# A change to a kernel

A Trainium2 kernel in raw Bass. Each change is traced through the code before it is run; then its result is given, and at the end why.

## The inputs

The reference program's inputs, by name, type and shape:

~~~text
L0_attn_hidden_states: float32 [1, 4096, 256]
L0_attn_position_embeddings: float32 [25, 256]
L0_attn_Wq: float32 [256, 256]
L0_attn_Wk: float32 [256, 256]
L0_attn_Wv: float32 [256, 256]
L0_attn_Wpost: float32 [256, 256]
L0_attn_Wrel: float32 [256, 256]
L0_attn_per_dim_scale: float32 [32]
L0_ffn_norm_weight: float32 [256]
L0_ffn_router_weight: float32 [8, 256]
L0_ffn_gate_up_weight: float32 [8, 1408, 256]
L0_ffn_down_weight: float32 [8, 256, 704]
L0_ffn_residual_alpha: float32 []
~~~

## The kernel

This version passes the check below. Parts that the changes do not touch are left out, as marked.

~~~python
from contextlib import ExitStack
import numpy as np
import concourse.bass as bass
from concourse import mybir
ALU = mybir.AluOpType
ACT = mybir.ActivationFunctionType
F32 = mybir.dt.float32
F32R = mybir.dt.float32r
I32 = mybir.dt.int32
AX_X = mybir.AxisListType.X
P = 128
T, D = 4096, 256
KD = D // P
H, DH = 8, 32
HM = 5
HC = P // DH
CHUNK, PAST = 12, 12
CTX = CHUNK + PAST
NPOS = CTX + 1
# ... lines 20 to 23 left out
GB = 9
GQ = GB * CHUNK
GK = GQ + PAST
NWIN = 3
NG = -(-(-(-T // CHUNK)) // GB)
# ... lines 29 to 33 left out
E, HID = 8, 704
TT = T // P
NB = (2 * T + E * (P - 1)) // P
NB_MIN = 2 * T // P
HALF = HID // 2
HCH = -(-HID // P)
HIDP = HCH * P
GU_COLS = KD * 2 * HID
WC = GU_COLS + HCH * D
NRING = 3
HI, LO = 0, 1
PASSES = ((HI, HI), (HI, LO), (LO, HI))
REST = HID - (HCH - 1) * P
NPC = 4
# ... lines 48 to 53 stand in the diff
TB = 8
# ... lines 55 to 72 stand in the diff
    c[:, C_ONE:C_ONE + P] = 1.0
    c[:, C_IOTA:C_IOTA + P] = p[None, :]
    blk = np.repeat(ORDER, CHUNK)
    before = blk[PAST:][None, :] - blk[:, None]
    c[:GK, C_MASK:C_MASK + GQ] = (before >= 0) & (before <= 1)
    c[:, C_TOK:C_TOK + TT] = P * np.arange(TT)[None, :] + p[:, None] + 1
    c[:, C_OOB] = OOB + 1 + p
    c[:, C_BLK:C_BLK + NB] = P * np.arange(NB)[None, :]
    c[:, C_EXP:C_EXP + E] = np.arange(E)[None, :]
    row = (blk + 1) * CHUNK + np.tile(np.arange(CHUNK), GB + 1)
    c[row, C_IN + np.arange(GK)] = 1.0
    c[np.arange(GK), C_OUT + np.roll(row, -PAST)] = 1.0
    key = np.arange(GK)
# ... lines 86 to 92 stand in the diff
            n = 4 * int(np.prod(shape[1:]))
            if at is None:
                at = cursor[0]
                cursor[0] += -(-n // 32) * 32
            return nc.alloc_sbuf_tensor_at(name, shape, dt, offset=at)
        def sem(name):
            return ctx.enter_context(nc.semaphore(name))
        psum = ctx.enter_context(nc.psum_tensor("psum", [P, 8, 512], F32))
        const = sb("const", [P, NC])
        att_w = sb("att_w", [P, 2, KD, D])
        WQ, WK = range(2)
        vp_w = sb("vp_w", [P, 2, 2, KD, D], F32R)
        WV, WP = range(2)
        rel_bd = sb("rel_bd", [P, KD, HC, NPOS])
        q_scale = sb("q_scale", [P, 8])
        gat_i = sb("gat_i", [P, NB], I32)
        sca_i = sb("sca_i", [P, NB], I32)
        slot_w = sb("slot_w", [P, NB])
        blk_slot = sb("blk_slot", [1, NB], I32)
# ... lines 112 to 133 stand in the diff
        sizes = dict(win=(NWIN + 1) * D, xnT=2 * KD * GK, qT=4 * KD * GQ, kT=4 * KD * GK, bd=2 * H * NPOS,
# ... lines 135 to 145 stand in the diff
        kT = at["kT"].rearrange("p (b k n) -> p b k n", b=4, k=KD)
        v1 = at["v1"].rearrange("p (b h n) -> p b h n", b=5, h=H)
        bd = at["bd"].rearrange("p (b n h) -> p b n h", b=2, h=H)
        spread = at["rep"].rearrange("p (b h n) -> p b h n", b=2, h=H)
        relT = at["relT"].rearrange("p (b k n) -> p b k n", b=2, k=KD)
        shifted = at["shb"].rearrange("p (b a n h) -> p b a n h", b=2, h=H, a=2)
        ex = at["ex"].rearrange("p (b h n) -> p b h n", b=2, h=H)
        o_sb = at["o"].rearrange("p (h n) -> p h n", h=H)
        res = at["res"].rearrange("p (b d) -> p b d", b=2)
        xv = sb("xv", [P, 2, KD, GK], F32R)
        oT_hi = sb("oT_hi", [P, KD, GK], F32R)
        oT_lo = sb("oT_lo", [P, KD, GK], F32R)
        xT = sb("xT", [P, 2, 2, KD, P], F32R, at=arena_at)
        hT = sb("hT", [P, 2, 2, HCH, P], F32R, at=arena_at + 4 * 4 * KD * P)
# ... lines 160 to 165 stand in the diff
        small = sb("small", [P, 8, TT])
        e8 = sb("e8", [P, 8, E])
        e8i = sb("e8i", [P, 3, E], I32)
        sl_i = sb("sl_i", [P, 4, TT], I32)
        al = sb("al", [P, 2])
        be = spare[0:1, 0:3, :].rearrange("p a n -> p (a n)")[:, 0:NB * E].rearrange("p (n e) -> p n e", e=E)
        bef = sb("bef", [1, 4, NB])
        rden = sb("rden", [P, H])
        tab = spare[:, 13, 0:3 * NB].rearrange("p (a n) -> p a n", n=NB)
# ... lines 175 to 187 stand in the diff
        s_vpw = sem("s_vpw")
        s_vph = sem("s_vph")
# ... lines 190 to 193 left out
        s_raw = [sem(f"s_raw{i}") for i in range(NST)]
        s_hi = sem("s_hi")
        s_spl = sem("s_spl")
        s_wst = [sem(f"s_wst{i}") for i in range(PCS)]
        s_w = sem("s_w")
        s_st = sem("s_st")
        s_rt = sem("s_rt")
# ... lines 201 to 210 stand in the diff
        s_ea = sem("s_ea")
        s_cnt = sem("s_cnt")
# ... lines 213 to 218 left out
        s_win = [sem(f"s_win{i}") for i in range(NWIN + 1)]
# ... lines 220 to 224 left out
        s_stok = sem("s_stok")
        s_t = sem("s_t")
        s_te = sem("s_te")
        s_q = sem("s_q")
# ... lines 229 to 239 left out
        s_ex = sem("s_ex")
# ... lines 241 to 253 left out
        s_g = [sem(f"s_g{i}") for i in range(NXG)]
        s_xt = sem("s_xt")
# ... lines 256 to 259 left out
        s_sg = sem("s_sg")
        s_h = sem("s_h")
# ... lines 262 to 268 left out
        TPS = 4
        S_R = TT // TPS + 1
        S_HOT = S_R + 5
        S_OH = S_R + 11
        NBAT = 2 * TT // TB
# ... lines 274 to 280 stand in the diff
            return min((g + 1) * GQ, T) - g * GQ
        def stores(g, b):
            return sum(i % 2 == b for i in range(g + 1))
# ... lines 284 to 296 stand in the diff
                eng.wait_ge(s_xn, t + 1)
            else:
                eng.wait_ge(s_xnd, t - XND + 1)
        def logit_tiles(s):
            return range(TPS * (s - 1), TPS * s) if 1 <= s and TPS * s <= TT else range(0)
# ... lines 302 to 314 stand in the diff
            while t0 < end:
                n = min(end, (t0 // P + 1) * P) - t0
                rows.append((t0 // P, t0 % P, t0 - (g * GQ - PAST), n))
                t0 += n
            return rows
        def windows(g):
            return sum(len(near_rows(i)) if i < NWIN else 1 for i in range(g + 1) if window(i) == window(g))
# ... lines 322 to 329 left out
        def _(sp):
            def load_part(i):
                first, last = PARTS[i]
                sp.dma_start(x_all[:, first:last, :], tile_rows(x, i)).then_inc(s_x[i], 16)
# ... lines 334 to 340 stand in the diff
            for i, w in enumerate((wv, wpost)):
                sp.dma_start(vp_raw[:, i, :, :], w.rearrange("(k p) e -> p k e", p=P)).then_inc(s_vpw, 16)
            load_part(2)
            sp.dma_start(pos_s[:, :, :], pos_t.rearrange("(k p) e -> p k e", p=P)).then_inc(s_rb, 16)
            sp.dma_start(wrel_s, wrel.rearrange("(k p) e -> p k e", p=P)).then_inc(s_rb, 16)
            sp.dma_start(rt_w[:, 0, :, :], router_t.rearrange("(k p) e -> p k e", p=P)).then_inc(s_small, 16)
            for k in range(KD):
                sp.dma_start(nwp[:, k:k + 1], norm_w[:, k * P:(k + 1) * P].rearrange("a p -> p a")).then_inc(s_small, 16)
            sp.dma_start(al[:, 0:1], alpha.to_broadcast([P, 1])).then_inc(s_small, 16)
            sp.wait_ge(s_ini, 6)
            for g in range(NWIN):
                for tile, first, row, n in near_rows(g):
                    sp.wait_ge(s_xn, tile + 1)
                    sp.dma_start(win[row:row + n, window(g), :], xn_all[first:first + n, tile, :]).then_inc(
# ... lines 355 to 357 left out
            def rows_stored(done, g):
                for i, (first, last) in enumerate(PARTS):
                    if max(g * GQ - PAST, 0) < last * P and (g + 1) * GQ > first * P:
                        sp.wait_ge(done[i], 16)
            def load_window(g):
                b = window(g)
                if b < NWIN:
                    sp.wait_ge(s_t, g - NWIN + 1)
# ... lines 366 to 372 stand in the diff
                sp.dma_start(xw[PAST:PAST + tokens(g), g % NXW, :], x[g * GQ:g * GQ + tokens(g), :]).then_inc(
                    s_xr[g % NXW], 16)
            def flat_out(g):
                sp.wait_ge(s_bde, g + 1)
                sp.dma_start(bd_d[g], bd[0:GQ, g % 2, :, :].rearrange("q n h -> q (n h)")).then_inc(s_bdw[g % 2], 16)
            def shift_in(g):
                b = g % 2
                sp.wait_ge(s_bdw[b], 16 * (g // 2 + 1))
                if g >= 2:
                    sp.wait_ge(s_rep, g - 1)
                src = bd_d[g].rearrange("(n c) f -> n (c f)", c=CHUNK)[:, 0:CHUNK * CTX * H].rearrange(
# ... lines 384 to 386 left out
                sp.dma_start(dst[0:r, 0:half], src[0:NODD, :, half:2 * half]).then_inc(s_band[b], 16)
                sp.dma_start(dst[0:r, half:2 * half], src[0:NODD, :, 0:half]).then_inc(s_band[b], 16)
                sp.dma_start(dst[r:GQ, :], src[NODD:GB]).then_inc(s_band[b], 16)
            def load_expert(e, i):
                sp.wait_ge(s_w, 1 + 16 * ((e - NRING) * LPE + i))
                half, cols = i // NPC, slice(i % NPC * PC, (i % NPC + 1) * PC)
                sp.dma_start(w_ring[:, e % NRING, half, cols].bitcast(F32), w_split[e, :, half, cols]).then_inc(s_w, 16)
            load_x(0)
            load_x(1)
            for s in range(NG + NSTEP):
# ... lines 397 to 402 left out
                if 5 <= s:
                    g = s - 5
                    sp.wait_ge(s_r2, g + 1)
                    sp.dma_start(out[g * GQ:g * GQ + tokens(g), :], res[PAST:PAST + tokens(g), g % 2, :]).then_inc(
# ... lines 407 to 409 left out
            sp.wait_ge(s_tab, 7)
            for i in range(PCS):
                sp.wait_ge(s_wst[i], 16 * split_stores(NSPL + i))
            for e in range(NRING, E):
                done = sp.value_load(first_blk[0:1, e - 2:e - 1], min_val=1, max_val=NB)
                sp.wait_ge(s_dn, done)
                for i in range(LPE):
                    load_expert(e, i)
            sp.wait_ge(s_w, 1 + 16 * (E - NRING) * LPE)
            for i in range(2):
# ... lines 420 to 428 stand in the diff
                pool.tensor_tensor(xw[0:GK, g % NXW, :], xw[0:GK, g % NXW, :], win[0:GK, window(g), :],
                                   ALU.add).then_inc(s_xs, 1)
            def split(n):
                e, cols = piece(n)
                hi, lo = w_ring[:, split_slot(e), HI, cols], w_ring[:, split_slot(e), LO, cols]
                pool.wait_ge(s_hi, n + 1)
                pool.tensor_tensor(lo, raw[:, n % NST, :], hi.bitcast(F32), ALU.subtract).then_inc(s_spl, 1)
                if e >= NRING:
                    pool.wait_ge(s_spl, n + 1)
                    pool.dma_start(w_split[e, :, :, cols], w_ring[:, split_slot(e), :, cols].bitcast(F32)).then_inc(
# ... lines 439 to 447 stand in the diff
            pool.memset(win[:, NWIN, :], 0.0).then_inc(s_ini, 1)
            pool.memset(v1[:, :, :, DH:HV], 1.0).then_inc(s_ini, 1)
            pool.memset(o_sb[:, :, :], 0.0).then_inc(s_ini, 1)
            pool.memset(spread[:, :, :, :], 0.0).then_inc(s_ini, 1)
            pool.memset(xw[:, :, :], 0.0).then_inc(s_ini, 1)
            pool.wait_ge(s_vph, 1)
            pool.tensor_tensor(vp_w[:, LO, :, :, :], vp_raw[:, :, :, :], vp_w[:, HI, :, :, :].bitcast(F32),
                               ALU.subtract).then_inc(s_vpl, 1)
# ... lines 456 to 462 stand in the diff
                if s < NG:
                    add_x(s)
                if 0 <= s - 3 < NG:
                    g = s - 3
                    pool.wait_ge(s_ex, g + 1)
# ... lines 468 to 477 stand in the diff
                pool.wait_ge(s_y, b + 1)
                pool.wait_ge(s_sc, 16 * b)
                pool.indirect_dma_start(
                    out=out, out_offset=bass.IndirectOffsetOnAxis(ap=sca_i[:, b:b + 1], axis=0),
                    in_=y[:, b % 2, :], in_offset=None, bounds_check=T - 1, oob_is_err=False,
# ... lines 483 to 494 left out
        def _(act):
            act.wait_ge(s_qs, 1)
            act.activation(q_scale[:, 3:4], q_scale[:, 2:3], ACT.Exp, scale=-1.0).then_inc(s_ea, 1)
            act.wait_ge(s_qs, 2)
            act.activation(q_scale[:, 5:6], q_scale[:, 4:5], ACT.Ln).then_inc(s_ea, 1)
            def deviation(i):
                first, last = CHUNKS[i]
                act.wait_ge(s_st, i + 1)
                act.activation(small[:, 0, first:last], small[:, 1, first:last], ACT.Sqrt).then_inc(s_sq, 1)
            def normalise(first, last):
                for t in range(first, last):
                    act.activation(xn_all[:, t, :], x_all[:, t, :], ACT.Identity, bias=small[:, 6, t:t + 1],
                                   scale=small[:, 2, t:t + 1]).then_inc(s_xn, 1)
            def store_xn(i):
                first, last = PARTS[i]
# ... lines 510 to 524 stand in the diff
            def normed_evac(t):
                act.wait_ge(s_nt, t + 1)
                if t >= 2:
                    act.wait_ge(s_lg, t - 1)
                act.activation(nrmT[:, t % 2, :, :], psum[:, 4, D:2 * D].rearrange("p (k n) -> p k n", k=KD),
# ... lines 530 to 542 stand in the diff
                act.activation(w_ring[:, split_slot(e), HI, cols], raw[:, n % NST, :], ACT.Copy).then_inc(s_hi, 1)
            for i in range(2):
                deviation(i)
                act.wait_ge(s_nb, i + 1)
# ... lines 547 to 550 left out
            def round_x(b):
                act.wait_ge(s_xt, b + 1)
# ... lines 553 to 556 left out
                for k in range(KD):
                    ins = act.activation(xT[:, b % 2, HI, k, :], psum[:, x_bank(b), k * P:(k + 1) * P], ACT.Copy,
                                         scale=nwp[:, k:k + 1])
                ins.then_inc(s_xte, 1)
            def evac_x(g):
# ... lines 562 to 566 left out
                act.activation(xnT[:, g % 2, :, :], turned, ACT.Copy).then_inc(s_te, 1)
            def repeat(g):
# ... lines 569 to 573 left out
                act.activation(spread[0:GQ, g % 2, :, 0:CTX],
                               shifted[0:GQ, g % 2, :, :, :].rearrange("p a n h -> p h (a n)"), ACT.Copy).then_inc(s_rep, 1)
            act.wait_ge(s_qs, 3)
# ... lines 577 to 584 stand in the diff
                    deviation(2)
                if s == 3:
# ... lines 587 to 589 left out
                if s == S_R + 1:
                    act.wait_ge(s_ra, 1)
                    act.activation(tile8(2), tile8(1), ACT.Exp).then_inc(s_ea, 1)
                if 0 <= s - 3 < NG:
                    g = s - 3
                    act.wait_ge(s_s, g + 1)
                    sc = psum[0:GK, 0:HC, 0:KD * GQ]
                    act.activation(sc, sc, ACT.Tanh, scale=1.0 / SOFTCAP).then_inc(s_th, 1)
                    act.wait_ge(s_th, g + 1)
                    if g >= 2:
# ... lines 600 to 605 stand in the diff
                    repeat(s - 2)
                if s < NG:
# ... lines 608 to 610 left out
                    if s >= 5:
# ... lines 612 to 623 stand in the diff
                        act.wait_ge(s_s, s - 3)
# ... lines 625 to 630 stand in the diff
                        load_raw(n)
# ... lines 632 to 639 stand in the diff
            def silu(b):
                act.wait_ge(s_gt, b + 1)
# ... lines 642 to 648 stand in the diff
                    act.wait_ge(s_dn, b - 1)
# ... lines 650 to 657 left out
        def _(dve):
# ... lines 659 to 663 left out
            def row(i, shape):
# ... lines 665 to 670 stand in the diff
            dve.wait_ge(s_ea, 1)
# ... lines 672 to 683 left out
            dve.tensor_scalar(q_scale[:, 0:1], q_scale[:, 6:7], float(Q_SCALE), None, ALU.mult).then_inc(s_qs, 1)
# ... lines 685 to 695 left out
            def spread_of(i):
# ... lines 697 to 700 left out
                dve.scalar_tensor_tensor(out=small[:, 6, c], in0=mean[:, c], scalar=-1.0, in1=small[:, 2, c],
                                         op0=ALU.mult, op1=ALU.mult).then_inc(s_nb, 1)
            def token_scale():
# ... lines 704 to 707 left out
                dve.reciprocal(s_tok[:, :], small[:, 3, :]).then_inc(s_stok, 1)
# ... lines 709 to 711 left out
            def layernorm(t):
                dve.tensor_scalar(xn_all[:, t, :], x_all[:, t, :], mean[:, t:t + 1], small[:, 2, t:t + 1],
                                  ALU.subtract, ALU.mult).then_inc(s_xnd, 1)
            dve.wait_ge(s_small, 16 * 4)
            dve.tensor_tensor(rt_w[:, 1, :, :], rt_w[:, 0, :, :],
                              nwp[:, :].rearrange("p (k a) -> p k a", a=1).to_broadcast([P, KD, E]),
                              ALU.mult).then_inc(s_rtw, 1)
# ... lines 719 to 723 left out
            def routing():
                dve.wait_ge(s_lg, TT)
                dve.wait_ge(s_stok, 1)
# ... lines 727 to 779 left out
                dve.tensor_scalar(in_use[:, 0:1], e8i[0:1, 1, E - 1:E], 7, None, ALU.logical_shift_right).then_inc(s_tab, 1)
                dve.tensor_scalar(in_use[:, 1:2], e8i[0:1, 1, E - 1:E], 3, None, ALU.logical_shift_right).then_inc(s_tab, 1)
# ... lines 782 to 807 left out
                dve.tensor_scalar(blk_load[:, :], bef[:, 3, :], 16.0 * LPE, 1.0, ALU.mult, ALU.add).then_inc(s_tab, 1)
# ... lines 809 to 816 left out
                for j in range(NBAT):
# ... lines 818 to 825 left out
                    dve.tensor_tensor(ohb[j % 2][:, :, 0, :], ohb[j % 2][:, :, 0, :],
                                      per(const[:, C_TOK + t:C_TOK + t + TB], NB), ALU.mult).then_inc(s_oh, 1)
                yield
                dve.wait_ge(s_inv, 2 * TT)
# ... lines 830 to 833 left out
                link(dve.tensor_scalar(tab[:, 2, :], tab[:, 0, :], 0.0, const[:, C_OOB:C_OOB + 1], ALU.is_equal,
                                       ALU.mult))
# ... lines 836 to 838 left out
            def hidden(b):
                dve.wait_ge(s_up, b + 1)
# ... lines 841 to 850 stand in the diff
                    ins = dve.scalar_tensor_tensor(out=xT[:, b % 2, LO, k, :], in0=psum[:, x_bank(b), k * P:(k + 1) * P],
                                                   scalar=nwp[:, k:k + 1], in1=xT[:, b % 2, HI, k, :].bitcast(F32),
                                                   op0=ALU.mult, op1=ALU.subtract)
                ins.then_inc(s_xtl, 1)
            route = routing()
            def rest_v(g):
                dve.wait_ge(s_te, g + 1)
# ... lines 858 to 860 left out
            for s in range(NG + NSTEP):
# ... lines 862 to 867 left out
                if 0 <= s - 4 < NG:
# ... lines 869 to 871 left out
                    dve.reciprocal(rden[0:GQ, :], pv[:, :, DH:HV].rearrange("p h n -> p (h n)")).then_inc(s_rc, 1)
# ... lines 873 to 875 left out
                    dve.tensor_tensor(o_sb[0:GQ, :, :], pv[:, :, 0:DH],
                                      rden[0:GQ, :].rearrange("p (h n) -> p h n", n=1).to_broadcast([GQ, H, DH]),
                                      ALU.mult).then_inc(s_o, 1)
                if 0 <= s - 3 < NG:
                    g = s - 3
                    dve.wait_ge(s_ex, g + 1)
                    dve.tensor_tensor(ex[0:GK, g % 2, HM:H, :], ex[0:GK, g % 2, HM:H, :],
                                      mask.rearrange("p (a n) -> p a n", a=1).to_broadcast([GK, H - HM, GQ]),
                                      ALU.mult).then_inc(s_mkd, 1)
# ... lines 885 to 901 left out
                if 0 <= s - 2 < NG:
# ... lines 903 to 906 left out
                    dve.tensor_copy(relT[:, g % 2, :, :],
                                    psum[:, 3, 0:KD * GQ].rearrange("p (k n) -> p k n", k=KD)).then_inc(s_rte, 1)
                if s + 1 < NG:
                    rest_v(s + 1)
                if s < NG:
# ... lines 912 to 914 left out
                    dve.tensor_scalar(kT[:, s % 4, :, :], psum[:, 1, 0:KD * GK].rearrange("p (k n) -> p k n", k=KD),
                                      float(K_SCALE), None, ALU.mult).then_inc(s_ke, 1)
# ... lines 917 to 919 left out
                    dve.tensor_copy(bd[0:GQ, s % 2, :, :],
                                    psum[0:GQ, 5, D:D + H * NPOS].rearrange("p (h n) -> p n h", h=H)).then_inc(s_bde, 1)
# ... lines 922 to 932 left out
            def rest_h(b):
# ... lines 934 to 938 left out
                dve.tensor_copy(hT[REST:P, b % 2, HI, HCH - 1, :],
                                hT[REST:P, b % 2, LO, HCH - 1, :].bitcast(F32)).then_inc(s_htb, 1)
            def weigh(b):
# ... lines 942 to 944 left out
                dve.tensor_scalar(y[:, b % 2, :], psum[:, 6, 0:D], slot_w[:, b:b + 1], None, ALU.mult).then_inc(s_y, 1)
# ... lines 946 to 951 left out
        @block.tensor
# ... lines 953 to 958 stand in the diff
                    pe.wait_ge(s_nte, u + 1)
                    if u == 0:
                        pe.wait_ge(s_rtw, 1)
                    for k in range(KD):
                        ins = mm(psum[:, 4, u * E:(u + 1) * E], nrmT[:, u % 2, k, :], rt_w[:, 1, k, :], k == 0, k == KD - 1)
                    ins.then_inc(s_lg, 1)
# ... lines 965 to 971 stand in the diff
                hot = spare[:, 12, :]
                mm(psum[:, 4, 0:TT * E], tri, hot, True, True).then_inc(s_cnt, 1)
                mm(psum[:, 4, TT * E:2 * TT * E], ones, hot, True, True).then_inc(s_cnt, 1)
# ... lines 975 to 980 left out
            def turn(g):
                pe.wait_ge(s_win[window(g)], 16 * windows(g))
                if g:
                    pe.wait_ge(s_te, g)
                    pe.wait_ge(s_xvl, g)
# ... lines 986 to 992 stand in the diff
                pe.wait_ge(s_g[b % NXG], 16 * (b // NXG + 1))
# ... lines 994 to 997 left out
                    pe.wait_ge(s_ve, NG)
# ... lines 999 to 1005 stand in the diff
                slots[b] = pe.value_load(blk_slot[0:1, b:b + 1], min_val=0, max_val=NRING - 1)
                pe.wait_ge(s_xtl, b + 1)
                for j in (0, 1, 2, 3) if b else (2, 3, 0, 1):
                    if b and j == 0:
                        pe.wait_ge(s_sg, b)
                    if b and j == 2:
                        pe.wait_ge(s_h, b)
                    if not b and j == 2:
                        pe.wait_ge(s_ex, NG)
                    for k in range(KD):
                        for px, pw in PASSES:
                            first = (k * 2 * HID) + j * HALF
# ... lines 1018 to 1025 left out
            def turn_h(b):
                pe.wait_ge(s_h, b + 1)
                if b:
# ... lines 1029 to 1036 stand in the diff
                pe.wait_ge(s_htb, b + 1)
                if b:
                    pe.wait_ge(s_y, b)
                slot = slots[b] if b < NB_MIN else pe.value_load(blk_slot[0:1, b:b + 1], min_val=0, max_val=NRING - 1)
                for c in range(HCH):
                    for ph, pw in PASSES if c < HCH - 1 else PASSES[:2]:
                        first = GU_COLS + c * D
# ... lines 1044 to 1047 left out
            def values(g):
                pe.wait_ge(s_mkd, g + 1)
                pe.wait_ge(s_ve, g + 1)
                if g:
                    pe.wait_ge(s_ote, g)
                for h in (*range(HM, H), *range(HM)):
                    if h == 0:
                        pe.wait_ge(s_mk, g + 1)
                    head = HC * (h % KD) + h // KD
                    ins = mm(psum[0:GQ, 6, head * HV:(head + 1) * HV], ex[0:GK, g % 2, h, :], v1[0:GK, g % 5, head, :],
                             True, True)
                ins.then_inc(s_pv, 1)
# ... lines 1060 to 1068 left out
            def scores(g):
                if g:
                    pe.wait_ge(s_ex, g)
                pe.wait_ge(s_qe, min(g + 3, NG))
                pe.wait_ge(s_rte, g + 1)
                pe.wait_ge(s_te, min(g + 4, NG))
# ... lines 1075 to 1080 left out
                for k in range(KD):
                    for i in range(HC):
                        r = slice(DH * i, DH * (i + 1))
                        ins = mm(psum[0:GK, i, k * GQ:(k + 1) * GQ], kT[r, g % 4, k, :], qT[r, g % 4, k, :], False, k == KD - 1)
                ins.then_inc(s_s, 1)
            def turn_biases(g):
                pe.wait_ge(s_rep, g + 1)
# ... lines 1088 to 1121 stand in the diff
                    pe.wait_ge(s_bde, s)
                    pe.wait_ge(s_ve, s)
                pe.wait_ge(s_xvl, s + 1)
                for k in range(KD):
                    for px, pw in PASSES:
                        ins = mm(psum[0:GK, 5, 0:D], xv[:, px, k, :], vp_w[:, pw, WV, k, :],
                                 k == 0 and (px, pw) == PASSES[0], k == KD - 1 and (px, pw) == PASSES[-1])
                ins.then_inc(s_v, 1)
            def biases(s):
                pe.wait_ge(s_qe, s + 1)
                pe.wait_ge(s_ve, s + 1)
                for k in range(KD):
# ... lines 1134 to 1140 stand in the diff
                for k in range(KD):
                    ins = mm(psum[:, 3, m * NPOS:(m + 1) * NPOS], wrel_s[:, k, m * P:(m + 1) * P], pos_s[:, k, :],
# ... lines 1143 to 1147 left out
            for s in range(NG + NSTEP):
                if s == NG + 3:
                    pe.wait_ge(s_spl, NSPL - 1)
                    gate_up(0)
# ... lines 1152 to 1157 stand in the diff
                if lt:
                    logits(lt[0])
                if s == S_R:
                    logits(TT)
                if 0 <= s - 4 < NG:
# ... lines 1163 to 1170 stand in the diff
                    turn_out(s - 4)
                if 0 <= s - 2 < NG:
                    turn_biases(s - 2)
# ... lines 1174 to 1182 stand in the diff
                    pe.wait_ge(s_qs, 3 + KD * HC)
                if s < NG:
# ... lines 1185 to 1191 stand in the diff
            pe.wait_ge(s_spl, NSPL)
            blocks = pe.value_load(in_use[0:1, 0:1], min_val=NB_MIN, max_val=NB)
# ... lines 1194 to 1204 left out
def kernel(**inputs):
# ... lines 1206 to 1211 left out
    arrays = {
# ... lines 1213 to 1219 left out
        "dim_scale": np.ascontiguousarray(arr("L0_attn_per_dim_scale").reshape(DH, 1)),
        "norm_w": np.ascontiguousarray(arr("L0_ffn_norm_weight").reshape(1, D)),
        "router_t": turned(arr("L0_ffn_router_weight"), 1, 0),
        "w_raw": weights(arr("L0_ffn_gate_up_weight"), arr("L0_ffn_down_weight")),
        "alpha": np.ascontiguousarray(arr("L0_ffn_residual_alpha").reshape(1, 1)),
        "const": constants(),
# ... lines 1226 to 1233 stand in the diff
    program(nc, *args)
    r = _run(nc, [{"in_" + n: a for n, a in arrays.items()}], core_ids=[0])
    return r.results[0]["out"].reshape(1, T, D)
~~~

## The check

Each version is built for the chip and then run in the instruction-level simulator with its race detector on. The run must end, and the outputs must be finite and agree with the reference within bounds. A version can fail by a data race, a semaphore race, a deadlock, NaN or inf, wrong values, a read of memory that it has not written, or a refusal by the build. The simulator fills memory that was never written with NaN and refuses most reads of bytes that still belong to an earlier tile. The race detector takes semaphore waits and drains, with what follows from them, as order. Queue order serves between TensorE's matmuls and transposes, except in the row-tile case below; on another engine it does not order a compute instruction's write after an earlier compute instruction's read, whatever the distance. It also counts as data races, when nothing orders them, two engines on one PSUM bank and 32-partition quadrant, reads included; two matmuls from different row tiles of one tiling mode into one bank and quadrant; and two Pool instructions in which different Q7 cores both read or both write the same 16 partitions, the cores being counted from each operand's start partition. A wait on an engine's compute instruction covers its earlier compute instructions. Most reads of SBUF or PSUM bytes last written under another tensor's name are refused, padding included.

## Change 1, to the kernel above

~~~diff
--- before.py
+++ after.py
@@ -48,6 +48,7 @@
 PC = WC // NPC
 NST = 4
 NXG = 5
+DX = D + 4
 NXW = 7
 LPE = 2 * NPC
 PCS = 2 * NPC
@@ -55,18 +56,19 @@
 NSTEP = 5
 OOB = 2 * T
 ALPHA_LO, ALPHA_HI = -0.5, 2.0
-C_ID, C_TRI, C_ONE, C_IOTA = 0, P, 2 * P, 3 * P
-C_MASK = 4 * P
+C_TRI, C_ONE, C_IOTA = 0, P, 2 * P
+C_MASK = 3 * P
 C_TOK = C_MASK + GQ
 C_OOB = C_TOK + TT
 C_BLK = C_OOB + 1
 C_EXP = C_BLK + NB
-C_IN = C_EXP + E
+C_REP = C_EXP + E
+NC = C_REP + GK
+C_ID = NC
+C_IN = C_ID + P
 C_OUT = C_IN + GK
-C_REP = C_OUT + GK
-NC = C_REP + GK
 def constants():
-    c = np.zeros((P, NC), np.float32)
+    c = np.zeros((P, C_OUT + GK), np.float32)
     p = np.arange(P)
     c[:, C_ID:C_ID + P] = np.eye(P)
     c[:, C_TRI:C_TRI + P] = p[:, None] < p[None, :]
@@ -86,7 +88,7 @@
     c[:, C_REP:C_REP + GK] = (p % DH)[:, None] == (key // HK * CHUNK + key % CHUNK)[None, :]
     return c
 def program(nc, x, pos_t, wq, wk, wv, wpost, wrel, dim_scale, norm_w, router_t, w_raw, alpha, const_d,
-            xn_d, nrm_d, bd_d, w_split, out):
+            xn_d, bd_d, w_split, out):
     with ExitStack() as ctx:
         cursor = [-(-nc.sbuf_base // 32) * 32]
         def sb(name, shape, dt=F32, at=None):
@@ -112,22 +114,28 @@
         blk_load = sb("blk_load", [1, NB], I32)
         first_blk = sb("first_blk", [1, E], I32)
         in_use = sb("in_use", [1, 2], I32)
-        xg = sb("xg", [P, NXG, D])
-        ident = const[:, C_ID:C_ID + P]
+        xg_at = cursor[0]
+        xg = sb("xg", [P, NXG, DX])
         tri = const[:, C_TRI:C_TRI + P]
         ones = const[:, C_ONE:C_ONE + P]
         iota = const[:, C_IOTA:C_IOTA + P]
         mask = const[0:GK, C_MASK:C_MASK + GQ]
         keys_of = const[:, C_REP:C_REP + GK]
-        perm_in = const[0:GK, C_IN:C_IN + GK]
-        perm_out = const[0:GK, C_OUT:C_OUT + GK]
+        turns = sb("turns", [P, P + 2 * GK], F32R)
+        xg_m = sb("xg_m", [P, NXG, DX], F32R, at=xg_at)
+        ident_m = turns[:, 0:P]
+        perm_in = turns[0:GK, P:P + GK]
+        perm_out = turns[0:GK, P + GK:P + 2 * GK]
         ring_at = cursor[0]
         w_ring = sb("w_ring", [P, NRING, 2, WC], F32R)
         raw_at = cursor[0]
         raw = sb("raw", [P, NST, PC])
+        turns_raw = sb("turns_raw", [P, P + 2 * GK], at=raw_at + 4 * 2 * KD * D * 4)
         vp_raw = sb("vp_raw", [P, 2, KD, D], at=raw_at)
         xn_all = sb("xn_all", [P, TT, D], at=ring_at)
+        xn_m = sb("xn_m", [P, TT, D], F32R, at=ring_at)
         x_all = sb("x_all", [P, TT, D], at=ring_at + 2 * 2 * WC * 4)
+        spare_at = cursor[0]
         spare = sb("spare", [P, 15, D])
         def tile8(i):
             return spare[:, i, :].rearrange("p (t e) -> p t e", e=E)
@@ -135,11 +143,16 @@
                      shb=2 * H * CTX, rep=2 * H * DH, relT=2 * KD * GQ, v1=5 * H * HV, ex=2 * H * GQ, xw=NXW * D, o=D, res=2 * D)
         arena_at = cursor[0]
         arena = sb("arena", [P, sum(sizes.values())])
-        at, off = {}, 0
+        arena_m = sb("arena_m", [P, sum(sizes.values())], F32R, at=arena_at)
+        at, at_m, off = {}, {}, 0
         for name, n in sizes.items():
             at[name] = arena[:, off:off + n]
+            at_m[name] = arena_m[:, off:off + n]
             off += n
         win = at["win"].rearrange("p (b d) -> p b d", b=NWIN + 1)
+        win_m = at_m["win"].rearrange("p (b d) -> p b d", b=NWIN + 1)
+        o_m = at_m["o"].rearrange("p (h n) -> p h n", h=H)
+        spread_m = at_m["rep"].rearrange("p (b h n) -> p b h n", b=2, h=H)
         xw = at["xw"].rearrange("p (b d) -> p b d", b=NXW)
         xnT = at["xnT"].rearrange("p (b k n) -> p b k n", b=2, k=KD)
         qT = at["qT"].rearrange("p (b k n) -> p b k n", b=4, k=KD)
@@ -160,6 +173,7 @@
         assert 4 * KD * P + 4 * HCH * P <= sum(list(sizes.values())[:list(sizes).index("rep")])
         sg = spare[:, 0:6, :].rearrange("p t n -> p (t n)")[:, 0:2 * HID].rearrange("p (b n) -> p b n", b=2)
         hb = spare[:, 6:12, :].rearrange("p t n -> p (t n)")[:, 0:2 * HIDP].rearrange("p (b n) -> p b n", b=2)
+        hb_m = sb("hb_m", [P, 2, HIDP], F32R, at=spare_at + 6 * D * 4)
         y = spare[:, 12:14, :]
         mv = sb("mv", [P, TT, 2])
         st6 = spare[:, 13, 0:TT * 6].rearrange("p (t n) -> p t n", n=6)
@@ -175,13 +189,15 @@
         rt_w = sb("rt_w", [P, 2, KD, E])
         nwp = sb("nwp", [P, KD])
         s_tok = sb("s_tok", [P, TT])
-        wrel_s = xg[:, 0:2, :]
+        wrel_s = xg[:, 0:2, 0:D]
         pos_s = xg[:, 2, 0:KD * NPOS].rearrange("p (k n) -> p k n", k=KD)
         nrmT = spare[:, 8:10, :].rearrange("p a (k n) -> p a k n", k=KD)
         oh = spare[:, 0:8, :].rearrange("p (b a) n -> p b (a n)", b=2).rearrange("p b (t n) -> p b t n", n=P)
         ohb = [t.rearrange("p a n -> p (a n)")[:, 0:TB * 2 * NB].rearrange("p (t a n) -> p t a n", a=2, n=NB)
                for t in (spare[:, 8:13, :], xg)]
         s_const = sem("s_const")
+        s_turns = sem("s_turns")
+        s_tr = sem("s_tr")
         s_dim = sem("s_dim")
         s_small = sem("s_small")
         s_attw = sem("s_attw")
@@ -201,10 +217,9 @@
         s_sq = sem("s_sq")
         s_xn = sem("s_xn")
         s_xnd = sem("s_xnd")
-        s_nrm = sem("s_nrm")
         s_ra = sem("s_ra")
         s_xnst = [sem(f"s_xnst{i}") for i in range(5)]
-        s_nrmst = sem("s_nrmst")
+        s_sst = sem("s_sst")
         s_nt = sem("s_nt")
         s_nte = sem("s_nte")
         s_lg = sem("s_lg")
@@ -274,7 +289,6 @@
         XCH = TT // 4
         X0 = XCH // 2
         PARTS = [(0, X0), (X0, XCH)] + [(i * XCH, (i + 1) * XCH) for i in range(1, TT // XCH)]
-        NRT = 4
         def window(g):
             return g % NWIN if g < NG - 1 else NWIN
         def tokens(g):
@@ -284,13 +298,11 @@
         def piece(n):
             return E - 1 - n // NPC, slice(n % NPC * PC, (n % NPC + 1) * PC)
         def split_slot(e):
-            return e if e < NRING else e % 2
+            return e if e < NRING else 1 if e >= E - 2 else e % 2
         def split_stores(n):
             return sum(piece(m)[0] >= NRING for m in range(n % PCS, n, PCS))
         NSPL = E * NPC
         CHUNKS = [(0, X0), (X0, XCH), (XCH, 2 * XCH), (2 * XCH, TT)]
-        S_N = 3
-        NPS = 4
         XND = XCH
         def normalised(eng, t):
             if t < XND:
@@ -302,13 +314,13 @@
         def late_tiles(s):
             return range(XCH, 2 * XCH) if s == 1 else range(2 * XCH + 4 * (s - 3), 2 * XCH + 4 * (s - 2)) if 3 <= s <= 6 else ()
         def pieces(s):
-            n = s - 4 if s < 8 else s - 7 if s >= 11 else -1
+            n = s - 3
             return range(n, n + 1) if 0 <= n < NSPL else range(0)
         def x_bank(b):
             return {0: 4, 1: 5}.get(b, 7)
         def tile_rows(dram, i):
             first, last = PARTS[i]
-            return dram[first * P:last * P, :].rearrange("(t p) d -> p t d", p=P)
+            return dram[first * P:last * P, 0:D].rearrange("(t p) d -> p t d", p=P)
         def near_rows(g):
             t0 = g * GQ - PAST if g else 0
             end, rows = g * GQ + GQ, []
@@ -334,7 +346,8 @@
             load_part(0)
             for i in range(HC):
                 sp.dma_start(q_scale[DH * i:DH * (i + 1), 1:2], dim_scale).then_inc(s_dim, 16)
-            sp.dma_start(const[:, :], const_d).then_inc(s_const, 16)
+            sp.dma_start(turns_raw[:, :], const_d[:, C_ID:C_OUT + GK]).then_inc(s_tr, 16)
+            sp.dma_start(const[:, :], const_d[:, 0:NC]).then_inc(s_const, 16)
             load_part(1)
             for i, w in enumerate((wq, wk)):
                 sp.dma_start(att_w[:, i, :, :], w.rearrange("(k p) e -> p k e", p=P)).then_inc(s_attw, 16)
@@ -366,7 +379,7 @@
                     sp.wait_ge(s_xs, g - NWIN + 1)
                 rows_stored(s_xnst, g)
                 sp.dma_start(win[0:PAST + tokens(g), b, :],
-                             xn_d[g * GQ - PAST:g * GQ + tokens(g), :]).then_inc(s_win[b], 16)
+                             xn_d[g * GQ - PAST:g * GQ + tokens(g), 0:D]).then_inc(s_win[b], 16)
             def load_x(g):
                 if g >= NXW:
                     sp.wait_ge(s_r2, g - NXW + 1)
@@ -420,9 +433,6 @@
                 sp.wait_ge(s_out[i], 16 * stores(NG - 1, i))
         @block.gpsimd
         def _(pool):
-            def normed(t):
-                normalised(pool, t)
-                pool.tensor_scalar(x_all[:, t, :], xn_all[:, t, :], s_tok[:, t:t + 1], None, ALU.mult).then_inc(s_nrm, 1)
             def add_x(g):
                 pool.wait_ge(s_xr[g % NXW], 16 * (g // NXW + 1))
                 pool.wait_ge(s_win[window(g)], 16 * windows(g))
@@ -439,9 +449,9 @@
                         s_wst[n % PCS], 16)
             def gather(b):
                 if b >= NXG:
-                    pool.wait_ge(s_xt, b - NXG + 1)
+                    pool.wait_ge(s_h, b - NXG + 1)
                 pool.indirect_dma_start(
-                    out=xg[:, b % NXG, :], out_offset=None, in_=nrm_d,
+                    out=xg[:, b % NXG, :], out_offset=None, in_=xn_d,
                     in_offset=bass.IndirectOffsetOnAxis(ap=gat_i[:, b:b + 1], axis=0),
                     bounds_check=T - 1, oob_is_err=False).then_inc(s_g[b % NXG], 16)
             pool.memset(win[:, 0, :], 0.0).then_inc(s_ini, 1)
@@ -456,7 +466,9 @@
             for s in range(NG + 3):
                 if s == NG - 1:
                     pool.wait_ge(s_tab, 7)
-                    pool.wait_ge(s_nrmst, 16 * (TT // NRT))
+                    for i in range(len(PARTS)):
+                        pool.wait_ge(s_xnst[i], 16)
+                    pool.wait_ge(s_sst, 16)
                     pool.wait_ge(s_rel, 1)
                 if s >= NG - 1:
                     gather(s - (NG - 1))
@@ -468,10 +480,6 @@
                     pool.tensor_tensor(ex[0:GK, g % 2, 0:HM, :], ex[0:GK, g % 2, 0:HM, :],
                                        mask.rearrange("p (a n) -> p a n", a=1).to_broadcast([GK, HM, GQ]),
                                        ALU.mult).then_inc(s_mk, 1)
-                if s == S_N:
-                    pool.wait_ge(s_stok, 1)
-                for t in range(NPS * (s - S_N), min(NPS * (s - S_N + 1), TT)) if s >= S_N else ():
-                    normed(t)
                 for n in pieces(s):
                     split(n)
             def scatter(b):
@@ -510,15 +518,16 @@
                 normalised(act, min(last, XND) - 1)
                 normalised(act, last - 1)
                 act.dma_start(tile_rows(xn_d, i), xn_all[:, first:last, :]).then_inc(s_xnst[i], 16)
-            def store_normed(i):
-                act.wait_ge(s_nrm, (i + 1) * NRT)
-                act.dma_start(nrm_d[i * NRT * P:(i + 1) * NRT * P, :].rearrange("(t p) d -> p t d", p=P),
-                              x_all[:, i * NRT:(i + 1) * NRT, :]).then_inc(s_nrmst, 16)
+            def store_scale():
+                act.wait_ge(s_stok, 1)
+                act.dma_start(xn_d[:, D:D + 1].rearrange("(t p) a -> p (t a)", p=P), s_tok[:, :],
+                              allow_slow_non_contiguous=True).then_inc(s_sst, 16)
             def load_raw(n):
                 if n < NSPL:
                     e, cols = piece(n)
                     if n == 0:
                         act.wait_ge(s_vpl, 1)
+                        act.wait_ge(s_turns, 1)
                     if n >= NST:
                         act.wait_ge(s_spl, n - NST + 1)
                     act.dma_start(raw[:, n % NST, :], w_raw[e, :, cols]).then_inc(s_raw[n % NST], 16)
@@ -530,13 +539,12 @@
                                ACT.Copy).then_inc(s_nte, 1)
             def round_piece(n):
                 e, cols = piece(n)
-                if n == NPC:
+                if split_slot(e) == 0 and split_slot(piece(n - 1)[0]) != 0:
                     for i in range(len(PARTS)):
                         act.wait_ge(s_xnst[i], 16)
-                    act.wait_ge(s_nrm, TT)
                     act.wait_ge(s_nt, TT)
                 if e == 2:
-                    act.wait_ge(s_nrmst, 16 * (TT // NRT))
+                    act.wait_ge(s_xnd, TT - XND)
                 if n >= PCS:
                     act.wait_ge(s_wst[n % PCS], 16 * split_stores(n))
                 act.wait_ge(s_raw[n % NST], 16 * (n // NST + 1))
@@ -577,8 +585,6 @@
             evac_x(0)
             for s in range(NG + NSTEP):
                 lt = logit_tiles(s)
-                for n in pieces(s - 1):
-                    load_raw(n + NST)
                 for n in pieces(s):
                     round_piece(n)
                 if s == 1:
@@ -600,6 +606,8 @@
                         act.wait_ge(s_pv, g - 1)
                     act.activation(ex[0:GK, g % 2, :, :].rearrange("p (i h) n -> p i (h n)", i=HC), sc, ACT.Exp,
                                    scale=SOFTCAP).then_inc(s_ex, 1)
+                for n in pieces(s - 1):
+                    load_raw(n + NST)
                 if lt:
                     normed_evac(lt[0])
                 if 0 <= s - 2 < NG:
@@ -612,12 +620,10 @@
                         act.wait_ge(s_pv, s - 4)
                     act.activation(v1[0:GK, s % 5, :, 0:DH], psum[0:GK, 5, 0:D].rearrange("p (h n) -> p h n", h=H),
                                    ACT.Copy).then_inc(s_ve, 1)
-                if lt:
-                    normed_evac(lt[1])
                 if s + 1 < NG:
                     evac_x(s + 1)
                 if lt:
-                    normed_evac(lt[2])
+                    normed_evac(lt[1])
                 if s < NG:
                     act.wait_ge(s_q, s + 1)
                     if s >= 4:
@@ -625,6 +631,7 @@
                     act.activation(qT[:, s % 4, :, :], psum[:, 0, 0:KD * GQ].rearrange("p (k n) -> p k n", k=KD),
                                    ACT.Copy, scale=q_scale[:, 0:1]).then_inc(s_qe, 1)
                 if lt:
+                    normed_evac(lt[2])
                     normed_evac(lt[3])
                 if s == 0:
                     for n in range(NST):
@@ -632,8 +639,8 @@
                 for i in range(2, len(PARTS)):
                     if s == (2, 5, 7)[i - 2]:
                         store_xn(i)
-                if 0 <= s - S_N - 1 < TT // NRT:
-                    store_normed(s - S_N - 1)
+                if s == S_R:
+                    store_scale()
                 if s == NG:
                     act.wait_ge(s_xs, NG)
                     round_x(0)
@@ -642,7 +649,7 @@
                 if b >= 2:
                     act.wait_ge(s_h, b - 1)
                 act.activation(sg[:, b % 2, :].rearrange("p (a n) -> p a n", a=2), psum[:, 0:2, 0:HALF],
-                               ACT.Silu).then_inc(s_sg, 1)
+                               ACT.Silu, scale=xg[:, b % NXG, D:D + 1]).then_inc(s_sg, 1)
             def round_h(b):
                 act.wait_ge(s_ht, b + 1)
                 if b >= 2:
@@ -665,6 +672,8 @@
                 return small[:, i, :].rearrange("p (t a) -> p t a", a=1).to_broadcast(shape)
             S8 = [P, TT, E]
             link(dve.memset(rel_bd[:, :, :, :], 0.0))
+            dve.wait_ge(s_tr, 16)
+            dve.tensor_copy(turns[:, :], turns_raw[:, :]).then_inc(s_turns, 1)
             dve.wait_ge(s_dim, 16 * HC)
             link(dve.tensor_scalar(q_scale[:, 6:7], q_scale[:, 1:2], -1.0, None, ALU.mult))
             dve.tensor_tensor(q_scale[:, 2:3], q_scale[:, 1:2], q_scale[:, 6:7], ALU.max).then_inc(s_qs, 1)
@@ -841,10 +850,13 @@
                 dve.wait_ge(s_sg, b + 1)
                 if b >= 2:
                     dve.wait_ge(s_ht, b - 1)
-                dve.tensor_tensor(hb[:, b % 2, 0:HID].rearrange("p (a n) -> p a n", a=2), psum[:, 2:4, 0:HALF],
-                                  sg[:, b % 2, :].rearrange("p (a n) -> p a n", a=2), ALU.mult)
-                dve.tensor_tensor(hb[:, b % 2, HID:HIDP], psum[:, 3, HALF - REST:HALF], sg[:, b % 2, HID - REST:HID],
-                                  ALU.mult).then_inc(s_h, 1)
+                scale = xg[:, b % NXG, D:D + 1]
+                dve.scalar_tensor_tensor(out=hb[:, b % 2, 0:HID].rearrange("p (a n) -> p a n", a=2),
+                                         in0=psum[:, 2:4, 0:HALF], scalar=scale,
+                                         in1=sg[:, b % 2, :].rearrange("p (a n) -> p a n", a=2),
+                                         op0=ALU.mult, op1=ALU.mult)
+                dve.scalar_tensor_tensor(out=hb[:, b % 2, HID:HIDP], in0=psum[:, 3, HALF - REST:HALF], scalar=scale,
+                                         in1=sg[:, b % 2, HID - REST:HID], op0=ALU.mult, op1=ALU.mult).then_inc(s_h, 1)
             def rest_x(b):
                 dve.wait_ge(s_xte, b + 1)
                 for k in range(KD):
@@ -953,6 +965,8 @@
         def _(pe):
             def mm(out_ap, lhs, rhs, first, last):
                 return pe.matmul(out_ap, lhs, rhs, start=first, stop=last)
+            def moved(out_ap):
+                return out_ap.bitcast(F32R)
             def logits(t):
                 if t >= 1:
                     u = t - 1
@@ -965,7 +979,7 @@
                 if t < TT:
                     normalised(pe, t)
                     for k in range(KD):
-                        ins = pe.transpose(psum[:, 4, D + k * P:D + (k + 1) * P], xn_all[:, t, k * P:(k + 1) * P], ident)
+                        ins = pe.transpose(moved(psum[:, 4, D + k * P:D + (k + 1) * P]), xn_m[:, t, k * P:(k + 1) * P], ident_m)
                     ins.then_inc(s_nt, 1)
             def count():
                 pe.wait_ge(s_cnt, 1)
@@ -986,7 +1000,7 @@
                 if g >= 4:
                     pe.wait_ge(s_ex, g - 3)
                 for k in range(KD):
-                    ins = pe.matmul(psum[:, 2, k * GK:(k + 1) * GK], win[0:GK, window(g), k * P:(k + 1) * P], perm_in,
+                    ins = pe.matmul(moved(psum[:, 2, k * GK:(k + 1) * GK]), win_m[0:GK, window(g), k * P:(k + 1) * P], perm_in,
                                     start=True, stop=True, is_transpose=True)
                 ins.then_inc(s_t, 1)
             def turn_x(b):
@@ -999,7 +1013,8 @@
                 if b == 2:
                     pe.wait_ge(s_r2, NG)
                 for k in range(KD):
-                    ins = pe.transpose(psum[:, x_bank(b), k * P:(k + 1) * P], xg[:, b % NXG, k * P:(k + 1) * P], ident)
+                    ins = pe.transpose(moved(psum[:, x_bank(b), k * P:(k + 1) * P]), xg_m[:, b % NXG, k * P:(k + 1) * P],
+                                       ident_m)
                 ins.then_inc(s_xt, 1)
             slots = [None] * NB
             def gate_up(b):
@@ -1029,8 +1044,8 @@
                     pe.wait_ge(s_hta, b)
                     pe.wait_ge(s_htb, b)
                 for c in range(HCH):
-                    ins = pe.transpose(psum[:, 4 + c // 3, (c % 3) * P:(c % 3 + 1) * P], hb[:, b % 2, c * P:(c + 1) * P],
-                                       ident)
+                    ins = pe.transpose(moved(psum[:, 4 + c // 3, (c % 3) * P:(c % 3 + 1) * P]),
+                                       hb_m[:, b % 2, c * P:(c + 1) * P], ident_m)
                 ins.then_inc(s_ht, 1)
             def down(b):
                 pe.wait_ge(s_hta, b + 1)
@@ -1088,34 +1103,38 @@
                 if g:
                     pe.wait_ge(s_ex, g)
                 for k in range(KD):
-                    ins = pe.transpose(psum[:, 3, k * GQ:(k + 1) * GQ],
-                                       spread[0:GQ, g % 2, HC * k:HC * (k + 1), :].rearrange("p h n -> p (h n)"),
-                                       ident[0:GQ, 0:GQ])
+                    ins = pe.transpose(moved(psum[:, 3, k * GQ:(k + 1) * GQ]),
+                                       spread_m[0:GQ, g % 2, HC * k:HC * (k + 1), :].rearrange("p h n -> p (h n)"),
+                                       ident_m[0:GQ, 0:GQ])
                 ins.then_inc(s_rt2, 1)
             def turn_out(g):
                 pe.wait_ge(s_o, g + 1)
                 for k in range(KD):
-                    ins = pe.matmul(psum[:, 6, k * GK:(k + 1) * GK],
-                                    o_sb[0:GK, HC * k:HC * (k + 1), :].rearrange("p h n -> p (h n)"), perm_out,
+                    ins = pe.matmul(moved(psum[:, 6, k * GK:(k + 1) * GK]),
+                                    o_m[0:GK, HC * k:HC * (k + 1), :].rearrange("p h n -> p (h n)"), perm_out,
                                     start=True, stop=True, is_transpose=True)
                 ins.then_inc(s_ot, 1)
-            def queries_keys(s):
-                src = xnT[:, s % 2, :, :]
+            def queries(s):
                 pe.wait_ge(s_te, s + 1)
                 if s:
                     pe.wait_ge(s_qe, s)
+                if s >= 3:
+                    pe.wait_ge(s_ex, s - 2)
+                for m in range(KD):
+                    for k in range(KD):
+                        ins = mm(psum[:, 0, m * GQ:(m + 1) * GQ], att_w[:, WQ, k, m * P:(m + 1) * P],
+                                 xnT[:, s % 2, k, PAST:GK], k == 0, k == KD - 1)
+                ins.then_inc(s_q, 1)
+            def keys(s):
+                pe.wait_ge(s_te, s + 1)
+                if s:
                     pe.wait_ge(s_ke, s)
                 if s >= 3:
                     pe.wait_ge(s_ex, s - 2)
                 for m in range(KD):
                     for k in range(KD):
-                        ins = mm(psum[:, 0, m * GQ:(m + 1) * GQ], att_w[:, WQ, k, m * P:(m + 1) * P],
-                                 src[:, k, PAST:GK], k == 0, k == KD - 1)
-                ins.then_inc(s_q, 1)
-                for m in range(KD):
-                    for k in range(KD):
                         ins = mm(psum[:, 1, m * GK:(m + 1) * GK], att_w[:, WK, k, m * P:(m + 1) * P],
-                                 src[:, k, :], k == 0, k == KD - 1)
+                                 xnT[:, s % 2, k, :], k == 0, k == KD - 1)
                 ins.then_inc(s_k, 1)
             def rows_v(s):
                 if s:
@@ -1134,7 +1153,7 @@
                     ins = mm(psum[0:GQ, 5, D + k * HC * NPOS:D + (k + 1) * HC * NPOS], qT[:, s % 4, k, :],
                              rel_bd[:, k, :, :].rearrange("p h n -> p (h n)"), True, True)
                 ins.then_inc(s_bd, 1)
-            pe.wait_ge(s_const, 16)
+            pe.wait_ge(s_turns, 1)
             turn(0)
             pe.wait_ge(s_rb, 32)
             for m in range(KD):
@@ -1152,6 +1171,8 @@
                 if s == S_HOT:
                     count()
                 tables(s - S_OH - 1)
+                if s == 3:
+                    pe.wait_ge(s_const, 16)
                 if 0 <= s - 3 < NG:
                     scores(s - 3)
                 lt = logit_tiles(s)
@@ -1163,8 +1184,6 @@
                     values(s - 4)
                 if s < NG:
                     rows_v(s)
-                if lt:
-                    logits(lt[1])
                 if 0 <= s - 5 < NG:
                     project(s - 5)
                 if 0 <= s - 4 < NG:
@@ -1174,9 +1193,13 @@
                 if s + 1 < NG:
                     turn(s + 1)
                 if lt:
+                    logits(lt[1])
+                if s < NG:
+                    queries(s)
+                if lt:
                     logits(lt[2])
                 if s < NG:
-                    queries_keys(s)
+                    keys(s)
                 if lt:
                     logits(lt[3])
                 if s == 0:
@@ -1185,7 +1208,6 @@
                     biases(s)
                 if s == NG:
                     pe.wait_ge(s_tab, 7)
-                    pe.wait_ge(s_nrmst, 16 * (TT // NRT))
                     turn_x(0)
                 if s == NG + 3:
                     turn_x(1)
@@ -1226,8 +1248,7 @@
     }
     nc = _bacc.Bacc("TRN2", target_bir_lowering=False, num_devices=1)
     args = [nc.dram_tensor("in_" + n, a.shape, mybir.dt.from_np(a.dtype), kind="ExternalInput").ap() for n, a in arrays.items()]
-    args.append(nc.dram_tensor("xn_d", (T, D), F32, kind="Internal").ap())
-    args.append(nc.dram_tensor("nrm_d", (T, D), F32, kind="Internal").ap())
+    args.append(nc.dram_tensor("xn_d", (T, DX), F32, kind="Internal").ap())
     args.append(nc.dram_tensor("bd_d", (NG, GQ, NPOS * H), F32, kind="Internal").ap())
     args.append(nc.dram_tensor("w_split", (E, P, 2, WC), F32, kind="Internal").ap())
     args.append(nc.dram_tensor("out", (T, D), F32, kind="ExternalOutput").ap())
~~~

### Trace

1. The hunks in order.
 - Constants: `DX = D + 4`. `C_ID`, `C_IN` and `C_OUT` move behind `NC`.
 - `nrm_d` is dropped.
 - `xg` widens to `[P, NXG, DX]`. `turns` (F32R) is new. `xg_m`, `xn_m`, `arena_m` and `hb_m` are new F32R tensors at the addresses of `xg`, `xn_all`, `arena` and the `hb` rows of `spare`. `turns_raw` starts inside `raw`.
 - Semaphores: `s_turns`, `s_tr` and `s_sst` arrive; `s_nrm` and `s_nrmst` go.
 - `split_slot` sends experts 6 and 7 to slot 1, and `pieces` starts at step 3.
 - SP loads `turns_raw`, and `const` only to `NC`.
 - Pool loses `normed`; the gather reads `xn_d` and waits on `s_h`.
 - ACT gets `store_scale`, a new slot-0 condition, a moved `load_raw` and a Silu scale.
 - DVE copies `turns` and scales `hidden`.
 - PE transposes in F32R, and `queries_keys` is split in two.

2. Sizes. GQ = 108, GK = 120, WC = 2816 + 1536 = 4352, PC = 1088. `raw` is 4 * 1088 * 4 = 17408 B per partition. `turns_raw` starts 16384 B in and holds 368 * 4 = 1472 B, so it ends at 17856, which is 448 B past `raw` and inside row 0 of `spare`. Does an early user of row 0 clash? `st6` is row 13 and `nrmT` is rows 8 and 9. The routing tiles wait on `s_lg`, which follows PE's `pe.wait_ge(s_turns, 1)`, after the DVE copy. `vp_raw` takes 4096 B, so it is disjoint. `load_raw(0)` has `act.wait_ge(s_turns, 1)`. The overhang does no harm on the printed lines. `const` shrinks by the 1472 B that `turns` adds, and `xg` grows by under 100 B.

3. Constants. `turns` is written by `dve.tensor_copy(turns[:, :], turns_raw[:, :])` under its own name as F32R, after `s_tr` reaches 16. Its column order, identity, `C_IN`, `C_OUT`, matches the slices `0:P`, `P:P + GK` and onward. PE later waits on `s_const` at s == 3, before its printed uses of `tri` and `ones`.

4. The first moving read is `turn(0)`. PE runs `pe.wait_ge(s_turns, 1)`, then `pe.wait_ge(s_win[window(0)], 16 * windows(0))`, and reads `win_m[0:GK, 0, k * P:(k + 1) * P]`. Who wrote those bytes, and under which name? `win` is `at["win"]`, a slice of the tensor `arena`. Its writers are `pool.memset(win[:, 0, :], 0.0)` and `sp.dma_start(win[row:row + n, window(g), :], ...)`. Both write as `arena`.

5. Does anything write through `arena_m` before that? `at_m` yields only `win_m`, `o_m` and `spread_m`. In the diff these three occur only as matmul or transpose operands. `win_m` is not a bitcast view of `arena`: it comes from `sb("arena_m", ..., F32R, at=arena_at)`, a separate allocation with its own name. The check refuses a read of bytes last written under another tensor's name, and these were last written under `arena`. The wait on `s_win` gives order in time but does not change the name. The refusal follows at the first transpose of the kernel.

6. The same pattern recurs. `xn_m` is read by `logits`, while `xn_all` is written by ACT's `normalise` and DVE's `layernorm`. `xg_m` is read by `turn_x`, while the gather writes `xg`. `hb_m` is read by `turn_h`, while `hidden` writes `hb`, a slice of `spare`. `spread_m` and `o_m` are read while `spread` and `o_sb` are written. In contrast, `w_ring[...].bitcast(F32)` keeps one name, and `xT` and `hT` over `arena` are written under their own names before being read.

7. Split slots. Expert 7 is pieces 0 to 3 and expert 6 is pieces 4 to 7; `split_slot` now gives 1 for both. Piece 4 therefore writes `w_ring[:, 1, HI, 0:1088]`, the bytes piece 0 used. Pool's `pool.dma_start(w_split[e, :, :, cols], ...)` for piece 0 still reads them. Which line makes piece 4 wait for that store? `if n >= PCS:` has PCS = 8, so piece 4 skips it. Its other wait, `s_raw[0]` at 32, leads to `load_raw(4)`, whose `s_spl >= 1` covers the subtraction but not the store issued afterwards.

8. The slot-0 condition first fires at n = 12 (expert 4), too late to help. Piece 8 (expert 5, also slot 1) waits on `s_wst[0]` for piece 0's store only, and piece 4's store counts on `s_wst[4]`. So the store's read and ACT's overwrite are unordered: a second fault, a data race. It is met at s = 7, since `pieces` gives n = s - 3, long after `turn(0)`.

9. Scale folding. `xn_d` column D receives `s_tok` under `s_sst`, and the gather waits for all five `s_xnst` and for `s_sst`. The token factor is linear in gate and up, so `Silu(scale * g)` times `scale * u` keeps the values. `scalar_tensor_tensor` takes one PSUM tensor and one SBUF tensor, and both SBUF operands are full-partition. The `[P, 1]` ACT scale is legal.

10. Slot reuse of `xg`: `pool.wait_ge(s_h, b - NXG + 1)` follows DVE's last scale read. DVE's `s_sg` wait covers the Silu read, and the block's transpose precedes its gate matmuls. The later wait is sufficient.

11. Removed `s_nrm` and `s_nrmst` waits. They protected `x_all` in slot 2 from expert 2's rounding. The printed replacement, `act.wait_ge(s_xnd, TT - XND)`, covers DVE's normalising reads, and ACT's own reads end with `s_xn` increments that PE and the stores wait for. Lines for `evac_x` are left out, so no further claim is made there.

12. `queries` and `keys`: `s_qe` guards bank 0, `s_ke` guards bank 1, and `s_ex` guards the scores that share both. Each half keeps its waits. The `moved` bitcast gives an output with the transpose's input dtype, which the Trainium skill's PSUM page requires: transposes write the input dtype uncast.

13. Forecast. Two faults stand. The race between piece 0's store and piece 4's rounding would be reported at step 7. The cross-name read at `turn(0)` happens on every schedule, as PE's first transpose, before any split piece. The refusal of `win_m` should therefore come first.

Verdict before the run: it reads memory that it has not written, or goes out of bounds (chance of passing: 5 in 100).

### Result

The version failed with a data race.

~~~text
RaceCondition: Single-core race (core 0)
WRITE(w_ring_64) without proper synchronization with prior op READ(w_ring_64) that updates s_wst0 to 16, but this WRITE only waited on s_wst0 >= 0. The prior op is SDMA packets on SWDGE queue 0 (qPoolDynamic) engines 0,1,2,3,4,5,6,7,8,9,10,11,12,13,14,15 (#0 on engine 0).
Prior Instruction I-847 :  PL DMACopy wait:S[s_spl]>=1 out=[dt.float32@w_split_set+7798784:[[4352, 256], [1, 1], [1, 1088]]] in=[dt.float32@w_ring_64_set+8704:[[26112, 128], [4352, 2], [1, 1088]]] queue=qPoolDynamic mode=Copy oob_is_err=True cce_op=AluOpType.bypass single_packet=False ant_dge_precooked=False  update:S[s_wst0]+=16
Current Instruction I-2072 : ACT Activation wait:S[s_raw0]>=32 out=[dt.float32r@w_ring_64_set+8704:[[26112, 128], [1, 1088]]] in=[dt.float32@raw_65_set:[[4352, 128], [1, 1088]], 0, 1, 0] func=ActivationFunctionType.Copy  update:S[s_hi]++1
~~~

## Trying a fix

Step 7 found this fault and step 8 its repeat at expert 5. `s_wst0` to 16 is piece 0's store; `s_raw0` >= 32 belongs to piece 4's rounding. Pieces 4 to 11 each need the store of piece n - 4, on `s_wst[(n - NPC) % PCS]`; keeping `split_slot` preserves the new schedule.

~~~diff
--- before.py
+++ after.py
@@ -546,4 +546,6 @@
                 if e == 2:
                     act.wait_ge(s_xnd, TT - XND)
+                if n >= NPC and split_slot(e) == split_slot(e + 1):
+                    act.wait_ge(s_wst[(n - NPC) % PCS], 16 * split_stores(n + NPC))
                 if n >= PCS:
                     act.wait_ge(s_wst[n % PCS], 16 * split_stores(n))
~~~

For n = 4 to 11 `split_stores(n + NPC)` is 1, so the wait asks for 16, exactly the store being overwritten. The next increment on each semaphore follows this wait through `s_hi`. Pool issued that store four steps earlier, so no cycle appears. Later slot reuse is covered by the old wait. The remaining risks are faults hidden so far: the F32R names over `arena` and `spare`, and the gather's reading of three columns of `xn_d` that no printed line writes. Chance of passing: 72 in 100.

The patched version produced NaN or inf.

~~~text
NonfiniteError: xn_d has 384 nan elements, 1.153846153846154% of the runs that the gather moves
~~~

### A second try, on top of the first

The run shows the first fault gone and another, which it hid, now reported: the race on `w_ring_64` no longer appears. The message counts 384 nan elements, 1.1538% of the runs gathered. With `DX = D + 4` a row of `xn_d` has 260 elements. `store_xn` fills columns 0 to D - 1 and `store_scale` fills column D alone; the last three are written by no printed line. One gather moves P = 128 rows, so 128 * 3 = 384, and 3 / 260 is 1.1538%. The cause is the widened `xn_d`, gathered in full rows. Nothing printed reads the three extra columns of `xg`, so a repair only has to stop moving them. Narrowing `xn_d` to D + 1 keeps each gathered row whole, and leaving `DX` alone keeps the row starts of `xg_m` as they are.

~~~diff
--- before.py
+++ after.py
@@ -452,5 +452,5 @@
                     pool.wait_ge(s_h, b - NXG + 1)
                 pool.indirect_dma_start(
-                    out=xg[:, b % NXG, :], out_offset=None, in_=xn_d,
+                    out=xg[:, b % NXG, 0:D + 1], out_offset=None, in_=xn_d,
                     in_offset=bass.IndirectOffsetOnAxis(ap=gat_i[:, b:b + 1], axis=0),
                     bounds_check=T - 1, oob_is_err=False).then_inc(s_g[b % NXG], 16)
@@ -1251,5 +1251,5 @@
     nc = _bacc.Bacc("TRN2", target_bir_lowering=False, num_devices=1)
     args = [nc.dram_tensor("in_" + n, a.shape, mybir.dt.from_np(a.dtype), kind="ExternalInput").ap() for n, a in arrays.items()]
-    args.append(nc.dram_tensor("xn_d", (T, DX), F32, kind="Internal").ap())
+    args.append(nc.dram_tensor("xn_d", (T, D + 1), F32, kind="Internal").ap())
     args.append(nc.dram_tensor("bd_d", (NG, GQ, NPOS * H), F32, kind="Internal").ap())
     args.append(nc.dram_tensor("w_split", (E, P, 2, WC), F32, kind="Internal").ap())
~~~

Each gathered run now holds D normalised values and the token scale, all written before the gather's waits on `s_xnst` and `s_sst`. Source and destination both have 257 elements per row, and the other slices of `xn_d` stop at D or D + 1, so they stay inside. The transposes read columns below D and the scale reads column D. The new risk is the odd row length in the indirect copy; a later fault in the scaled blocks may also still be hidden. Chance of passing: 85 in 100.

The patched version passed the check.

The pass confirms both mends together: ACT waits for the stores under pieces 4 to 11, and the gather moves no unwritten column. It cures both; the narrower `xn_d` was tested only with the wait in place, and nothing ran on a chip. For pieces 8 to 11 the old `s_wst` wait is now redundant. "Nothing printed reads the three extra columns of `xg`" is false: `ohb` spans them, but holds one-hot values before the gathers.

## Why change 1 failed

The deciding rule comes from the Trainium skill's DMA page: a DMA is known to have finished only at its full semaphore increment. The subtraction's `s_spl` says nothing of a store issued after it. In the kernel before, `e % 2` alternated the slots of the stored experts, so a slot was reused eight pieces later and `if n >= PCS:` fitted.

The second fault falls under the check's demand for memory that has been written. The gather moves whole rows, so every column of the row needs a writer, even one that no later instruction uses. The old `xn_d` had exactly D columns, all stored by `store_xn`.

A chip could be harmed by the first fault: `w_split` for expert 7 could receive expert 6's values. The gap of several pieces makes that less likely, so harm is possible, not certain. The second fault moved padding that neither the transposes nor the scale operands read, so on a chip it would not have changed the output by the printed lines.

The trace in hindsight. Steps 7 and 8 found the race, but step 13 ranked it behind "The refusal of `win_m` should therefore come first". Step 4 names the writers rightly; steps 5 and 6 took the cross-name rule to cover F32R tensors laid over live bytes by `at=`. The first run got past `turn(0)` to piece 4, and the patched version passes with `win_m`, `xn_m`, `hb_m` and the others kept, so such reads are not refused here. The printed text does not say why the rule, as stated, leaves them out.

Step 9 missed a place. It checked column D of `xn_d` but not the width of the row that the gather takes. Comparing the columns stored with the columns gathered would have shown columns 257 to 259 without a writer; the second run reported them.

Step 11 is false in part. The removed `act.wait_ge(s_nrm, TT)` in `round_piece` guarded `xn_all` in slot 0, which Pool's `normed` read, and not `x_all` in slot 2. Dropping it is harmless, because `normed` is gone as well.

To carry over. When a slot mapping changes how soon a ring slot is reused, recompute for each write which earlier piece lies under it, and check that some wait before the write covers that piece's store; a wait written for the old distance may cover another one. When a row is widened, check that each column a copy moves has a writer.
